# Semaphore waits and issue order in the attention (phase a) and autocorrelation/expert (phase c) pipelines of the audio tower kernel

A Trainium2 kernel in raw Bass, reviewed for correctness before it was run.

## The reference

~~~python
import numpy as np
import jax
import jax.numpy as jnp
def _softmax(x, axis=-1):
    return jax.nn.softmax(x, axis=axis)
def _gelu(x):
    return jax.nn.gelu(x, approximate=True)
def _silu(x):
    return jax.nn.silu(x)
def _sigmoid(x):
    return jax.nn.sigmoid(x)
def _layernorm(x, axis=-1, eps=1e-05):
    m = jnp.mean(x, axis=axis, keepdims=True)
    v = jnp.var(x, axis=axis, keepdims=True)
    return (x - m) / jnp.sqrt(v + eps)
def _scatter_add(tgt, idx, src, axis=0):
    return tgt.at[idx].add(src)
def _segment_sum(src, seg, n):
    return jax.ops.segment_sum(src, seg, n)
kernel_name = 'mk_audio_tower_d2_tok_audfeat512_r4_5506f5'
def setup_inputs(seed: int=0):
    np.random.seed(seed)
    _w = jnp.asarray
    def _rec_inputs():
        import jax
        import jax.numpy as jnp
        _rk = jax.random.key(seed)
        x = 7.22013e-05 + 1.00017 * jax.random.normal(jax.random.fold_in(_rk, 1), (64, 375, 128), jnp.float32)
        return x
    x = _rec_inputs()
    def _L0_tok_setup():
        import jax, jax.numpy as jnp
        import numpy as np
        D_MODEL = 128
        N_HEADS = 4
        EPS = 1e-05
        def _layernorm(x, g, b):
            m = jnp.mean(x, axis=-1, keepdims=True)
            v = jnp.mean((x - m) ** 2, axis=-1, keepdims=True)
            return (x - m) * jax.lax.rsqrt(v + EPS) * g + b
        key = jax.random.key(seed)
        ks = jax.random.split(key, 12)
        B, S, d, H = (4, 1024, D_MODEL, N_HEADS)
        s = 1.0 / np.sqrt(d)
        inp = {'X': jax.random.normal(ks[0], (B, S, d), dtype=jnp.float32), 'rseq': 128, 'g1': jnp.ones((d,), jnp.float32), 'b1': jnp.zeros((d,), jnp.float32), 'Wq': jax.random.normal(ks[1], (H, d, d), jnp.float32) * s, 'bq': jnp.zeros((H, d), jnp.float32), 'Wk': jax.random.normal(ks[2], (H, d, d), jnp.float32) * s, 'bk': jnp.zeros((H, d), jnp.float32), 'Wv': jax.random.normal(ks[3], (H, d, d), jnp.float32) * s, 'bv': jnp.zeros((H, d), jnp.float32), 'Wo': jax.random.normal(ks[4], (H * d, d), jnp.float32) / np.sqrt(H * d), 'bo': jnp.zeros((d,), jnp.float32), 'g2': jnp.ones((d,), jnp.float32), 'b2': jnp.zeros((d,), jnp.float32), 'Wf': jax.random.normal(ks[5], (d, d), jnp.float32) * s, 'bf': jnp.zeros((d,), jnp.float32)}
        return inp
    _L0_tok_all = _L0_tok_setup()
    _L0_tok_in = {k: v for k, v in _L0_tok_all.items() if k in ('g1', 'b1', 'Wq', 'bq', 'Wk', 'bk', 'Wv', 'bv', 'Wo', 'bo', 'g2', 'b2', 'Wf', 'bf')}
    del _L0_tok_all
    def _L0_attn_setup():
        import math
        import jax, jax.numpy as jnp
        import numpy as np
        FACTOR = 1
        key = jax.random.key(seed)
        k1, k2 = jax.random.split(key, 2)
        B, T, D = (8, 1024, 128)
        x = jax.random.normal(k1, (B, T, D), dtype=jnp.float32)
        W = jax.random.normal(k2, (D, D), dtype=jnp.float32) / math.sqrt(D)
        b = jnp.zeros((D,), dtype=jnp.float32)
        return {'x': x, 'W': W, 'b': b}
    _L0_attn_all = _L0_attn_setup()
    _L0_attn_in = {k: v for k, v in _L0_attn_all.items() if k in ('W', 'b')}
    del _L0_attn_all
    def _L0_ffn_setup():
        import jax, jax.numpy as jnp
        import numpy as np
        B, C, IN_LEN, OUT_LEN, E, TOP_K, N_I = (1, 2048, 128, 128, 8, 2, 16)
        key = jax.random.key(seed)
        ks = jax.random.split(key, 8)
        w = lambda k, shape, sc=0.02: jax.random.normal(k, shape, dtype=jnp.float32) * sc
        return {'x': jax.random.normal(ks[0], (B, C, IN_LEN), dtype=jnp.float32), 'Ins_tk': jax.random.normal(ks[1], (B, N_I, OUT_LEN), dtype=jnp.float32), 'gate_w': w(ks[2], (IN_LEN, E)), 'expert_w': w(ks[3], (E, IN_LEN, OUT_LEN)), 'expert_b': jnp.zeros((E, OUT_LEN), dtype=jnp.float32), 'gamma_w': w(ks[4], (E, OUT_LEN)), 'beta_w': w(ks[5], (E, OUT_LEN, OUT_LEN)), 'rmod_w': w(ks[6], (OUT_LEN, E))}
    _L0_ffn_all = _L0_ffn_setup()
    _L0_ffn_in = {k: v for k, v in _L0_ffn_all.items() if k in ('Ins_tk', 'gate_w', 'expert_w', 'expert_b', 'gamma_w', 'beta_w', 'rmod_w')}
    del _L0_ffn_all
    def _L1_attn_setup():
        import jax, jax.numpy as jnp
        import numpy as np
        key = jax.random.key(seed)
        x = jax.random.normal(key, (8, 512, 128), dtype=jnp.float32)
        return {'x': x}
    _L1_attn_all = _L1_attn_setup()
    _L1_attn_in = {k: v for k, v in _L1_attn_all.items() if k in ()}
    del _L1_attn_all
    def _L1_ffn_setup():
        import jax, jax.numpy as jnp
        import numpy as np
        B, L, H, E, F, C = (8, 2048, 128, 8, 256, 2)
        key = jax.random.key(seed)
        ks = jax.random.split(key, 4)
        x = jax.random.normal(ks[0], (B, L, H), jnp.float32)
        Wg = jax.random.normal(ks[1], (H, E), jnp.float32) * H ** (-0.5)
        W1 = jax.random.normal(ks[2], (E, H, F), jnp.float32) * H ** (-0.5)
        b1 = jnp.zeros((E, F), jnp.float32)
        W2 = jax.random.normal(ks[3], (E, F, H), jnp.float32) * F ** (-0.5)
        b2 = jnp.zeros((E, H), jnp.float32)
        return {'x': x, 'Wg': Wg, 'W1': W1, 'b1': b1, 'W2': W2, 'b2': b2}
    _L1_ffn_all = _L1_ffn_setup()
    _L1_ffn_in = {k: v for k, v in _L1_ffn_all.items() if k in ('Wg', 'W1', 'b1', 'W2', 'b2')}
    del _L1_ffn_all
    return {'x': x, 'L0_tok_g1': _L0_tok_in['g1'], 'L0_tok_b1': _L0_tok_in['b1'], 'L0_tok_Wq': _L0_tok_in['Wq'], 'L0_tok_bq': _L0_tok_in['bq'], 'L0_tok_Wk': _L0_tok_in['Wk'], 'L0_tok_bk': _L0_tok_in['bk'], 'L0_tok_Wv': _L0_tok_in['Wv'], 'L0_tok_bv': _L0_tok_in['bv'], 'L0_tok_Wo': _L0_tok_in['Wo'], 'L0_tok_bo': _L0_tok_in['bo'], 'L0_tok_g2': _L0_tok_in['g2'], 'L0_tok_b2': _L0_tok_in['b2'], 'L0_tok_Wf': _L0_tok_in['Wf'], 'L0_tok_bf': _L0_tok_in['bf'], 'L0_attn_W': _L0_attn_in['W'], 'L0_attn_b': _L0_attn_in['b'], 'L0_ffn_Ins_tk': _L0_ffn_in['Ins_tk'], 'L0_ffn_gate_w': _L0_ffn_in['gate_w'], 'L0_ffn_expert_w': _L0_ffn_in['expert_w'], 'L0_ffn_expert_b': _L0_ffn_in['expert_b'], 'L0_ffn_gamma_w': _L0_ffn_in['gamma_w'], 'L0_ffn_beta_w': _L0_ffn_in['beta_w'], 'L0_ffn_rmod_w': _L0_ffn_in['rmod_w'], 'L1_ffn_Wg': _L1_ffn_in['Wg'], 'L1_ffn_W1': _L1_ffn_in['W1'], 'L1_ffn_b1': _L1_ffn_in['b1'], 'L1_ffn_W2': _L1_ffn_in['W2'], 'L1_ffn_b2': _L1_ffn_in['b2']}
def reference(x, L0_tok_g1, L0_tok_b1, L0_tok_Wq, L0_tok_bq, L0_tok_Wk, L0_tok_bk, L0_tok_Wv, L0_tok_bv, L0_tok_Wo, L0_tok_bo, L0_tok_g2, L0_tok_b2, L0_tok_Wf, L0_tok_bf, L0_attn_W, L0_attn_b, L0_ffn_Ins_tk, L0_ffn_gate_w, L0_ffn_expert_w, L0_ffn_expert_b, L0_ffn_gamma_w, L0_ffn_beta_w, L0_ffn_rmod_w, L1_ffn_Wg, L1_ffn_W1, L1_ffn_b1, L1_ffn_W2, L1_ffn_b2):
    import jax
    import jax.numpy as jnp
    def _L0_tok_ref(X, rseq, g1, b1, Wq, bq, Wk, bk, Wv, bv, Wo, bo, g2, b2, Wf, bf):
        import jax, jax.numpy as jnp
        import numpy as np
        D_MODEL = 128
        N_HEADS = 4
        EPS = 1e-05
        def _layernorm(x, g, b):
            m = jnp.mean(x, axis=-1, keepdims=True)
            v = jnp.mean((x - m) ** 2, axis=-1, keepdims=True)
            return (x - m) * jax.lax.rsqrt(v + EPS) * g + b
        d = X.shape[-1]
        X1 = _layernorm(X, g1, b1)
        Xkv = X1[:, :rseq, :]
        Xq = X1[:, rseq:, :]
        Q = jnp.einsum('bqd,hde->bhqe', Xq, Wq) + bq[None, :, None, :]
        K = jnp.einsum('bkd,hde->bhke', Xkv, Wk) + bk[None, :, None, :]
        V = jnp.einsum('bkd,hde->bhke', Xkv, Wv) + bv[None, :, None, :]
        scores = jnp.einsum('bhqe,bhke->bhqk', Q, K) / d ** 0.5
        A = jax.nn.softmax(scores, axis=-1)
        Z = jnp.einsum('bhqk,bhke->bhqe', A, V)
        B, H, Qn, _ = Z.shape
        Z = Z.transpose(0, 2, 1, 3).reshape(B, Qn, H * d)
        Z = Z @ Wo + bo
        Z = Z + Xq
        Z = _layernorm(Z, g2, b2)
        return Z @ Wf + bf
    def _L0_attn_ref(x, W, b):
        import math
        import jax, jax.numpy as jnp
        import numpy as np
        FACTOR = 1
        B, T, D = x.shape
        q = x @ W + b
        qf = q.astype(jnp.float32)
        q_fft = jnp.fft.rfft(qf, axis=1)
        corr_freq = q_fft * jnp.conj(q_fft)
        corr_time = jnp.fft.irfft(corr_freq, n=T, axis=1)
        corr = corr_time.mean(axis=-1)
        topk = min(FACTOR * int(math.log2(T)), T)
        _, delays = jax.lax.top_k(corr, topk)
        idx = (jnp.arange(T)[None, None, :] + delays[:, :, None]) % T
        shifted = jnp.take_along_axis(qf[:, None, :, :], idx[..., None], axis=2)
        context = shifted.mean(axis=1)
        return context + x
    def _L0_ffn_ref(x, Ins_tk, gate_w, expert_w, expert_b, gamma_w, beta_w, rmod_w):
        import jax, jax.numpy as jnp
        import numpy as np
        B, C, IN_LEN, OUT_LEN, E, TOP_K, N_I = (1, 2048, 128, 128, 8, 2, 16)
        Bx, Cx, L = x.shape
        xf = x.reshape(-1, L)
        ins = Ins_tk[0]
        router_gamma = jnp.mean(ins @ rmod_w, axis=0)
        logits = xf @ gate_w + router_gamma
        probs = jax.nn.softmax(logits.astype(jnp.float32), axis=-1)
        rw, sel = jax.lax.top_k(probs, TOP_K)
        combine = jnp.sum(jax.nn.one_hot(sel, E, dtype=rw.dtype) * rw[..., None], axis=1)
        gam = jnp.mean(ins @ gamma_w.T, axis=0)
        bet = jnp.einsum('nh,ehd->ed', ins, beta_w) / N_I
        eo = jnp.einsum('nl,eld->end', xf, expert_w) + expert_b[:, None, :]
        mod = gam[:, None, None] * eo + bet[:, None, :]
        out = jnp.einsum('ne,end->nd', combine, mod)
        return out.reshape(Bx, Cx, OUT_LEN)
    def _L1_attn_ref(x):
        import jax, jax.numpy as jnp
        import numpy as np
        scores = jax.nn.softmax(jnp.einsum('bsd,btd->bst', x, x), axis=-1)
        return jnp.einsum('bst,btd->bsd', scores, x)
    def _L1_ffn_ref(x, Wg, W1, b1, W2, b2):
        import jax, jax.numpy as jnp
        import numpy as np
        B, L, H, E, F, C = (8, 2048, 128, 8, 256, 2)
        b, l, h = x.shape
        e = Wg.shape[1]
        k = min(max(int(l * C / e), 1), l)
        S = jax.nn.softmax(x @ Wg, axis=-1)
        St = jnp.swapaxes(S, 1, 2)
        G, I = jax.lax.top_k(St, k)
        ex = jnp.take_along_axis(x[:, None], I[..., None], axis=2)
        hmid = jax.nn.gelu(jnp.einsum('bekh,ehf->bekf', ex, W1) + b1[None, :, None, :], approximate=False)
        out = jnp.einsum('bekf,efh->bekh', hmid, W2) + b2[None, :, None, :]
        vals = G[..., None] * out
        new_x = jnp.zeros_like(x).at[jnp.arange(b)[:, None, None], I].add(vals)
        return new_x
    h = _L0_tok_ref(x, 128, L0_tok_g1, L0_tok_b1, L0_tok_Wq, L0_tok_bq, L0_tok_Wk, L0_tok_bk, L0_tok_Wv, L0_tok_bv, L0_tok_Wo, L0_tok_bo, L0_tok_g2, L0_tok_b2, L0_tok_Wf, L0_tok_bf)
    h = h + _L0_attn_ref(_layernorm(h, axis=-1), L0_attn_W, L0_attn_b)
    h = h + _L0_ffn_ref(_layernorm(h, axis=-1), L0_ffn_Ins_tk, L0_ffn_gate_w, L0_ffn_expert_w, L0_ffn_expert_b, L0_ffn_gamma_w, L0_ffn_beta_w, L0_ffn_rmod_w)
    h = h + _L1_attn_ref(_layernorm(h, axis=-1))
    h = h + _L1_ffn_ref(_layernorm(h, axis=-1), L1_ffn_Wg, L1_ffn_W1, L1_ffn_b1, L1_ffn_W2, L1_ffn_b2)
    return h
_drawn_inputs = setup_inputs
def setup_inputs(seed=0):
    import zlib
    import numpy as np
    out = dict(_drawn_inputs(seed))
    spreads = {'L0_tok_g1': (1.0, 0.2),
     'L0_tok_b1': (0.0, 0.1),
     'L0_tok_bq': (0.0, 0.1),
     'L0_tok_bk': (0.0, 0.8),
     'L0_tok_bv': (0.0, 0.1),
     'L0_tok_bo': (0.0, 0.1),
     'L0_tok_g2': (1.0, 0.2),
     'L0_tok_b2': (0.0, 0.1),
     'L0_tok_bf': (0.0, 0.1),
     'L0_attn_b': (0.0, 0.1),
     'L0_ffn_expert_b': (0.0, 0.8),
     'L1_ffn_b1': (0.0, 0.8),
     'L1_ffn_b2': (0.0, 0.549)}
    factors = {'L0_ffn_Ins_tk': 7.308,
     'L0_ffn_gate_w': 8.0,
     'L0_ffn_expert_w': 8.0,
     'L0_ffn_gamma_w': 8.0,
     'L0_ffn_beta_w': 7.581,
     'L0_ffn_rmod_w': 8.0}
    for name, (base, spread) in spreads.items():
        noise = np.random.default_rng([zlib.crc32(name.encode()), seed]).standard_normal(out[name].shape)
        drawn = base * np.exp(spread * noise) if base else spread * noise
        out[name] = jnp.asarray(drawn.astype(out[name].dtype))
    for name, factor in factors.items():
        out[name] = (out[name] * factor).astype(out[name].dtype)
    return out
~~~

## The kernel before

This version failed with a data race:

~~~text
PsumBankConflict: PSUM bank conflict (core 0): PE WRITE(bank1) and the earlier DVE READ(bank1) both use PSUM bank 1, partitions 0-31, and nothing orders them: the earlier instruction is DVE instruction #39 and engine PE is only synchronized with DVE instructions through #32. Two engines may not access one 2048-byte PSUM bank within the same 32-partition quadrant at the same time, reads included and whether or not their bytes overlap (here partitions 0-127 on DVE and 0-127 on PE): the bank is one single-ported RAM per partition and the hardware does not arbitrate. On trn2 the NEFF runs to completion and NRT reports TRAINIUM_NC_ERROR_TYPE_PSUM_COLLISION (NRT_EXEC_COMPLETED_WITH_ERR, code 1004), a colliding read can return corrupted data and a colliding Activation or DVE write is mostly dropped; measured for every pairing of a PE write, an Activation read or write and a DVE read or write in one block, clean across quadrants and across banks. Order the two with a semaphore wait, or put them on different banks. (neuron-cc's scheduler fences such pairs, in a pass concourse does not run; Tile serializes the accesses to each PSUM bank.)
Prior Instruction I-6085 : DVE TensorTensor wait:S[a_Q]>=1 out=[dt.float32@wide_set+1520:[[16384, 128], [1, 496]]] in=[dt.float32@bank1_set:[[512, 128], [1, 496]], dt.float32@cols_set+4:[[12, 128], [1, 2], [0, 248]]] op=AluOpType.add  update:S[a_Qe]++1
[cut]
~~~

Parts that the change does not touch are left out, as marked.

~~~python
from contextlib import ExitStack
import concourse.bass as bass
from concourse import mybir
F32 = mybir.dt.float32
ALU = mybir.AluOpType
ACT = mybir.ActivationFunctionType
AX = mybir.AxisListType
EPS = 1e-5
LOWEST = -3e38
TAKEN = 3e38
CHOSEN = -2e38
SHIFT = 64.0
def is_live(b, n):
    return not isinstance(b, int) or 0 <= b < n
def wait(eng, sem, value):
    if not isinstance(value, int) or value > 0:
        eng.wait_ge(sem, value)
def dma_count(b, slot, slots, per):
    if isinstance(b, int):
        return (b // slots + 1) * per
    return (b - slot) * (per // slots) + per
def walk(eng, n, lead, unroll, tail, step):
# ... lines 23 to 30 left out
def audio_tower(nc, x, tab_fwd_cos, tab_fwd_sin, tab_inv_cos, tab_inv_sin,
# ... lines 32 to 34 left out
    N, S, D = x.shape
    H = Wq.shape[0]
    T = out.shape[1]
    KV = S - T
    C = 2
    P = (T + C - 1) // C
    TP = C * P
    LAST = T - P
    NI = ins.shape[1]
    E = gate_w.shape[1]
    F = W1.shape[2]
    FC = F // D
    K = min(max(T * 2 // E, 1), T)
    DELAYS = 1
    while 2 ** (DELAYS + 1) <= T:
        DELAYS += 1
    NF = T // 2 + 1
    PAIRS = (DELAYS - 1) // 2
    assert D == 128 and KV == 128 and T % 2 == 1 and DELAYS % 2 == 1 and NF == P and N <= 128
    assert E == 8 and N % 16 == 0 or N == 24
    SCALE = float(D) ** -0.5
    EK = E * K
    NB = 4
    KB = EK // NB
    Q4 = 4
    U, LEAD, TAIL = 4, 8, 5
    UE, LEADE, TAILE = 8, 16, 9
    with ExitStack() as ctx:
        def sb(name, shape, dt=F32):
            return ctx.enter_context(nc.sbuf_tensor(name, shape, dt))
        def sem(name):
            return ctx.enter_context(nc.semaphore(name))
        bank = [ctx.enter_context(nc.psum_tensor(f"bank{i}", [128, 512], F32)) for i in range(8)]
        h = sb("h", [P, N, C, D])
        wide = sb("wide", [128, 64 * 256])
        narrow = sb("narrow", [128, 5600])
        ident = sb("ident", [128, 128])
        fwd = sb("fwd", [P, 2, C, NF])
        inv = sb("inv", [NF, 2, TP])
# ... lines 74 to 125 left out
        a_in = [sem(f"a_in{i}") for i in range(2)]
        (a_bn, a_mv, a_ve, a_rstd, a_xn, a_res0, a_res, a_T, a_xT, a_Q, a_Qe, a_K, a_Ke, a_V, a_Ve,
         a_S, a_mx, a_sub, a_exp, a_sum, a_rcp, a_An, a_AT, a_ATe, a_AV, a_y) = [
            sem(s) for s in ("a_bn a_mv a_ve a_rstd a_xn a_res0 a_res a_T a_xT a_Q a_Qe a_K a_Ke a_V a_Ve "
                             "a_S a_mx a_sub a_exp a_sum a_rcp a_An a_AT a_ATe a_AV a_y").split()]
        (b_bn, b_mv, b_ve, b_rstd, b_yn, b_T, b_ynT, b_H, b_h, b_bn2, b_mv2, b_ve2, b_rstd2, b_x, b_res,
# ... lines 132 to 134 left out
        k_mm, k_cp, k_own = sem("k_mm"), sem("k_cp"), sem("k_own")
        (c_G, c_I, c_h, c_bn, c_mv, c_ve, c_rstd, c_x, c_T, c_xT, c_L, c_lg, c_m8, c_sel, c_mr, c_sub, c_exp,
         c_sum, c_rcp, c_cu, c_c, c_CT, c_cT, c_B, c_hb, c_E, c_stt, c_act, c_add1, c_add2, c_out) = [
            sem(s) for s in ("c_G c_I c_h c_bn c_mv c_ve c_rstd c_x c_T c_xT c_L c_lg c_m8 c_sel c_mr c_sub "
                             "c_exp c_sum c_rcp c_cu c_c c_CT c_cT c_B c_hb c_E c_stt c_act c_add1 c_add2 "
                             "c_out").split()]
        (d_bn, d_mv, d_ve, d_rstd, d_x, d_T, d_xT, d_G, d_E, d_O, d_rcp, d_h, d_bn2, d_mv2, d_ve2, d_rstd2,
         d_x2, d_T2, d_xT2, d_L, d_mx, d_sub, d_exp, d_sum, d_rcp2, d_S) = [
# ... lines 143 to 174 left out
        A_QT = [piece(D, H, TP) for _ in range(2)]
        A_KT = [piece(D, H, KV) for _ in range(2)]
        A_xk = [piece(KV, D) for _ in range(2)]
        A_xq = [piece(P, C, D) for _ in range(2)]
        A_V = [piece(KV, H, D) for _ in range(4)]
        A_A = [[piece(P, H, KV) for _ in range(C)] for _ in range(2)]
        A_AT = [piece(KV, C, H, P) for _ in range(2)]
# ... lines 182 to 226 left out
        C_c = [piece(P, C, E) for _ in range(2)]
        C_cT = [piece(C * E, P) for _ in range(2)]
        C_G = [piece(NF, 2, D) for _ in range(2)]
        C_h = [piece(P, C, D) for _ in range(4)]
        C_x = [piece(P, C, D) for _ in range(2)]
        C_xT = [piece(D, TP) for _ in range(4)]
        C_t = piece(P, C, E // 2, D)
# ... lines 234 to 250 left out
        D_E = [piece(P, C, TP) for _ in range(2)]
        D_x2 = [piece(P, C, D) for _ in range(2)]
        D_xT2 = [piece(D, TP) for _ in range(2)]
        GB = 128 // E
        NG = N // GB
# ... lines 256 to 263 left out
        E_PT = [piece(KB, C, NB, P) for _ in range(8)]
# ... lines 265 to 272 left out
        E_P = [piece(P, C, E, K) for _ in range(2)]
        E_PG = [piece(P, C, E, K) for _ in range(1)]
# ... lines 275 to 330 left out
        def _(pool):
# ... lines 332 to 340 left out
            nc.gpsimd.iota(slotno[:, :], [[1, K]], base=0, channel_multiplier=0,
                           allow_small_or_imprecise_dtypes=True)
            nc.gpsimd.memset(ident[:, :], 0.0).then_inc(c_set, 1)
            pool.wait_ge(c_set, 2)
            nc.gpsimd.affine_select(out=ident[:, :], in_=ident[:, :], compare_op=ALU.not_equal, fill=1.0, base=0,
                                    pattern=[[-1, 128]], channel_multiplier=1).then_inc(c_set, 1)
            pool.wait_ge(w_prep, 16 * 10)
# ... lines 348 to 394 left out
            def phase_c(t, r):
                b = t - 1
                if is_live(b, N):
                    s = (r - 1) % 2
                    root(b, r, C_mv[s][:, :, 1], C_ve[s], C_rstd[s], c_ve, c_rstd, c_mv, c_x)
                b = t - 4
                if is_live(b, N):
                    pool.wait_ge(c_act, C * (b + 1))
                    wait(pool, c_out, b)
                    half = E // 4
                    nc.gpsimd.tensor_tensor(C_u, C_t[:, :, 0:half, :], C_t[:, :, half:, :], ALU.add)\
# ... lines 406 to 425 left out
                    for c in range(C):
                        gate = gates[:, c, E * t:E * t + E] if isinstance(t, int) else gates[:, c, bass.ds(t * E, E)]
                        nc.gpsimd.tensor_tensor(E_PG[0][:, c], E_P[s][:, c],
                                                gate.unsqueeze(2).broadcast_to([P, E, K]),
                                                ALU.mult).then_inc(e_PG, 1)
            walk(pool, N, LEADE, UE, 0, phase_e)
        @block.tensor
        def _(pe):
            mm, tr = nc.tensor.matmul, nc.tensor.transpose
            pe.wait_ge(c_set, 4)
            pe.wait_ge(w_prep, 16 * 10)
            for i in range(H):
                last = tr(bank[0][:, i * D:(i + 1) * D], wv[:, i, :], ident[:, :])
            last.then_inc(p_mm, 1)
            mm(bank[1][:, 0:1], insT, ninv, start=True, stop=True)
            tr(bank[2][:, 0:E], gam_w, ident[0:E, 0:E]).then_inc(p_mm, 1)
            pe.wait_ge(p_cp, 4)
            for i in range(H):
                mm(bank[3][0:P, 0:D], bvwide[:, i, :], wo[:, i, :], start=(i == 0), stop=(i == H - 1))
            for i in range(H):
                last = mm(bank[4][:, i * D:(i + 1) * D], wvT[:, i, :], wo[:, i, :], start=True, stop=True)
            last.then_inc(p_mm, 1)
            mm(bank[5][0:P, 0:E], inswide[:, 0:P], rmod, start=True, stop=True)
            mm(bank[5][0:C * E, 16:17], gamT.rearrange("p c e -> p (c e)"), insmean, start=True, stop=True)
            mm(bank[6][:, 0:E], inswide, gamT[:, 0, :], start=True, stop=True)
            for c in range(C):
                for e in range(E):
                    at = (c * E + e) * C * E
                    last = mm(bank[7][0:C * E, c * D:(c + 1) * D], inssel[:, at:at + C * E], beta[:, e, :],
                              start=(e == 0), stop=(e == E - 1))
            last.then_inc(p_mm, 1)
            def phase_a(t, r):
                if isinstance(t, int) and t == 0:
                    pe.wait_ge(w_main, 16 * 23)
                    pe.wait_ge(p_cp, 10)
                b = t - 2
                if is_live(b, N):
                    s = (r - 2) % 2
                    pe.wait_ge(a_xT, b + 1)
                    for i in range(H):
                        if i == 0:
                            wait(pe, a_ATe, 2 * (b - 2))
                        if i == H // 2:
                            wait(pe, a_y, b - 3)
                        last = mm(bank[1 + i // 2][:, (i % 2) * TP:(i % 2 + 1) * TP], wq[:, i, :],
                                  A_xT[s][:, KV:], start=True, stop=True)
                        if i % 2 == 1:
                            last.then_inc(a_Q, 1)
                b = t - 3
                if is_live(b, N):
                    s = (r - 3) % 2
                    pe.wait_ge(a_Qe, 2 * b + 2)
                    pe.wait_ge(a_Ke, b + 1)
                    for c in range(C):
                        wait(pe, a_sub, 2 * b + c - 1)
                        for i in range(H):
                            last = mm(bank[5 + c][0:P, i * KV:(i + 1) * KV], A_QT[s][:, i, c * P:(c + 1) * P],
                                      A_KT[s][:, i, :], start=True, stop=True)
                        last.then_inc(a_S, 1)
                b = t - 1
                if is_live(b, N):
                    s = (r - 1) % 2
                    pe.wait_ge(a_xn, b + 1)
                    wait(pe, a_xT, b)
                    tr(bank[0][:, 0:KV], A_xn[s][:, 0, :], ident[:, :])
                    for c in range(C):
                        last = tr(bank[0][:, KV + c * P:KV + (c + 1) * P], A_xn[s][0:P, 1 + c, :], ident[0:P, 0:P])
                    last.then_inc(a_T, 1)
                b = t - 4
                if is_live(b, N):
                    s = (r - 4) % 2
                    for c in range(C):
                        pe.wait_ge(a_An, 2 * b + c + 1)
                        wait(pe, a_ATe, 2 * b - 1 + c)
                        if c == 1:
                            pe.wait_ge(a_Qe, min(2 * b + 5, 2 * N) if isinstance(b, int) else 2 * b + 5)
                        for i in range(H):
                            last = tr(bank[7 if c == 0 else 1][:, i * P:(i + 1) * P], A_A[s][c][:, i, :],
                                      ident[0:P, 0:P])
                        last.then_inc(a_AT, 1)
                b = t - 5
                if is_live(b, N):
                    s = (r - 5) % 2
                    pe.wait_ge(a_ATe, 2 * b + 2)
                    pe.wait_ge(a_Ve, b + 1)
                    pe.wait_ge(a_Qe, min(2 * b + 8, 2 * N) if isinstance(b, int) else 2 * b + 8)
                    wait(pe, a_y, b)
                    for c in range(C):
# ... lines 514 to 529 left out
            def phase_b(t, r):
# ... lines 531 to 543 left out
                if is_live(b, N):
# ... lines 545 to 547 left out
                    for c in range(C):
                        last = tr(bank[0][:, c * P:(c + 1) * P], B_yn[s][:, c, :], ident[0:P, 0:P])
                    last.then_inc(b_T, 1)
                b = t - 4
# ... lines 552 to 564 left out
                    for c in range(C):
                        last = mm(bank[1][0:P, c * D:(c + 1) * D], B_ynT[s][:, c * P:(c + 1) * P], wf[:, :],
                                  start=True, stop=True)
                    last.then_inc(b_H, 1)
                b = t - 3
                if is_live(b, N):
                    s = (r - 3) % 2
                    pe.wait_ge(b_x, b + 1)
                    wait(pe, b_xT, b)
                    for c in range(C):
                        last = tr(bank[2][:, c * P:(c + 1) * P], B_x[s][:, c, :], ident[0:P, 0:P])
                    last.then_inc(b_T2, 1)
            walk(pe, N, LEAD, U, TAIL, phase_b)
            pe.wait_ge(b_P, N)
            mm(bank[5][0:N, 0:NF], power[:, :], inv[:, 0, 0:NF], start=True, stop=True).then_inc(k_mm, 1)
            pe.wait_ge(k_cp, 5)
            tr(bank[6][0:NF, 0:N], K_w, ident[0:N, 0:N]).then_inc(k_mm, 1)
            pe.wait_ge(k_cp, 6)
            mm(bank[7][0:NF, 0:N], fwd[:, 0, 0, :], K_wT, start=True, stop=True).then_inc(k_mm, 1)
            def phase_c(t, r):
                if isinstance(t, int) and t == 0:
                    pe.wait_ge(k_cp, 7)
                b = t - 1
                if is_live(b, N):
                    s = (r - 1) % 2
                    pe.wait_ge(c_G, b + 1)
                    wait(pe, c_h, b)
                    for c in range(C):
                        for k in range(2):
                            last = mm(bank[0][0:P, c * D:(c + 1) * D], inv[:, k, c * P:(c + 1) * P],
                                      C_G[s][:, k, :], start=(k == 0), stop=(k == 1))
                    last.then_inc(c_I, 1)
                b = t - 3
                if is_live(b, N):
                    s = (r - 3) % 4
                    pe.wait_ge(c_xT, b + 1)
                    wait(pe, c_lg, b)
                    for c in range(C):
                        last = mm(bank[2][0:P, c * E:(c + 1) * E], C_xT[s][:, c * P:(c + 1) * P], gatew[:, :],
                                  start=True, stop=True)
                    last.then_inc(c_L, 1)
                b = t - 4
                if is_live(b, N):
                    s = (r - 4) % 2
                    pe.wait_ge(c_c, b + 1)
                    wait(pe, c_hb, b)
                    tr(bank[7][0:C * E, 0:P], C_c[s].rearrange("p c e -> p (c e)"), ident[0:P, 0:P]).then_inc(c_CT, 1)
                    for c in range(C):
                        for k in range(2):
                            if k == 0:
                                wait(pe, c_stt, E * b - 1 + c)
                            else:
                                wait(pe, c_act, C * (b - 1) + c + 1)
                            mm(bank[3 + 2 * c + k][0:P, :], C_xT[(r - 4) % 4][:, c * P:(c + 1) * P],
                               wx[:, k * E // 2:(k + 1) * E // 2, :].rearrange("p e d -> p (e d)"),
                               start=True, stop=True).then_inc(c_E, 1)
                        if c == 0:
                            pe.wait_ge(c_cT, b + 1)
                            for cc in range(C):
                                last = mm(bank[7][0:P, 128 + cc * D:128 + (cc + 1) * D], C_cT[s], bmod[:, cc, :],
                                          start=True, stop=True)
                            last.then_inc(c_B, 1)
                b = t - 2
                if is_live(b, N):
                    s = (r - 2) % 2
                    pe.wait_ge(c_x, b + 1)
                    wait(pe, c_xT, b)
                    for c in range(C):
                        last = tr(bank[1][:, c * P:(c + 1) * P], C_x[s][:, c, :], ident[0:P, 0:P])
                    last.then_inc(c_T, 1)
            walk(pe, N, LEAD, U, TAIL, phase_c)
            def phase_d(t, r):
                if isinstance(t, int) and t == 0:
                    pe.wait_ge(c_out, N)
                b = t - 3
                if is_live(b, N):
                    s = (r - 3) % 2
                    pe.wait_ge(d_E, b + 1)
                    wait(pe, d_h, b)
                    for c in range(C):
                        for k in range(C):
                            m = P if k < C - 1 else LAST
                            last = mm(bank[2][0:P, c * (D + 1):(c + 1) * (D + 1)],
                                      D_E[s][0:m, k, c * P:(c + 1) * P], D_x[(r - 3) % 4][0:m, k, :],
                                      start=(k == 0), stop=(k == C - 1))
                    last.then_inc(d_O, 1)
                b = t - 1
                if is_live(b, N):
                    s = (r - 1) % 2
                    pe.wait_ge(d_x, b + 1)
                    wait(pe, d_xT, b)
                    for c in range(C):
                        last = tr(bank[0][:, c * P:(c + 1) * P], D_x[(r - 1) % 4][:, c, 0:D], ident[0:P, 0:P])
                    last.then_inc(d_T, 1)
                b = t - 5
                if is_live(b, N):
                    s = (r - 5) % 2
                    pe.wait_ge(d_xT2, b + 1)
                    wait(pe, d_sub, b)
                    for c in range(C):
                        last = mm(bank[4][0:P, c * E:(c + 1) * E], D_xT2[s][:, c * P:(c + 1) * P], wg[:, :],
                                  start=True, stop=True)
                    last.then_inc(d_L, 1)
                b = t - 2
                if is_live(b, N):
                    s = (r - 2) % 2
                    pe.wait_ge(d_xT, b + 1)
                    wait(pe, d_E, b)
                    for c in range(C):
                        last = mm(bank[1][0:P, c * TP:(c + 1) * TP], D_xT[s][:, c * P:(c + 1) * P], D_xT[s],
                                  start=True, stop=True)
                    last.then_inc(d_G, 1)
                b = t - 4
                if is_live(b, N):
# ... lines 679 to 681 left out
                    for c in range(C):
                        last = tr(bank[3][:, c * P:(c + 1) * P], D_x2[s][:, c, :], ident[0:P, 0:P])
                    last.then_inc(d_T2, 1)
            walk(pe, N, LEAD, U, TAIL, phase_d)
            pe.wait_ge(d_S, N)
            for g in range(NG):
# ... lines 688 to 690 left out
                for c in range(C):
                    last = tr(bank[g % 2][0:rows_g, c * P:(c + 1) * P], gates[:, c, g * 128:g * 128 + rows_g],
                              ident[0:P, 0:P])
                last.then_inc(t_mm, 1)
            for g in range(NG):
# ... lines 696 to 699 left out
                for c in range(C):
                    last = tr(bank[2 + g % 2][0:P, c * 128:c * 128 + rows_g], T_id[g % 2][0:rows_g, c * P:(c + 1) * P],
                              ident[0:rows_g, 0:rows_g])
                last.then_inc(t_mm2, 1)
            def phase_e(t, r):
# ... lines 705 to 707 left out
                if is_live(b, N):
# ... lines 709 to 712 left out
                    for k in range(NB):
                        last = tr(bank[6][0:KB, k * D:(k + 1) * D],
                                  E_vt[q][:, (r - 9) % 4, 2 * k:2 * k + 2, :].rearrange("p e k -> p (e k)"),
                                  ident[:, :])
                    last.then_inc(e_VT, 1)
                q5 = t - 5 - (r - 5) % 4
# ... lines 719 to 762 left out
                if is_live(b, N):
                    for c in range(C):
                        pe.wait_ge(e_PG, C * b + c + 1)
                        wait(pe, e_PTe, C * (b - 1) + c + 1)
                        for k in range(NB):
                            last = tr(bank[1 + c][0:KB, k * P:(k + 1) * P],
                                      E_PG[0][:, c, 2 * k:2 * k + 2, :].rearrange("p e k -> p (e k)"),
                                      ident[0:P, 0:P])
                        last.then_inc(e_PT, 1)
                if live_q:
# ... lines 773 to 775 left out
        def _(act):
            fn, copy = nc.scalar.activation, nc.scalar.copy
            def phase_a(t, r):
                if isinstance(t, int) and t == 0:
# ... lines 780 to 794 left out
                if is_live(b, N):
                    s = (r - 4) % 2
                    for c in range(C):
                        act.wait_ge(a_AT, 2 * b + c + 1)
                        wait(act, a_AV, b - 1)
                        copy(A_AT[s][:, c].rearrange("p h k -> p (h k)"), bank[7 if c == 0 else 1][:, 0:H * P])\
                            .then_inc(a_ATe, 1)
                b = t - 2
                if is_live(b, N):
                    act.wait_ge(a_V, b + 1)
                    wait(act, a_AV, b - 3)
                    copy(A_V[(r - 2) % 4].rearrange("p h d -> p (h d)"), bank[4][:, :]).then_inc(a_Ve, 1)
            walk(act, N, LEAD, U, TAIL, phase_a)
            def phase_b(t, r):
                if isinstance(t, int) and t == 0:
                    act.wait_ge(a_y, N)
                b = t - 1
                if is_live(b, N):
                    s = (r - 1) % 2
                    act.wait_ge(b_T, b + 1)
                    wait(act, b_H, b - 1)
                    fn(B_ynT[s], bank[0][:, 0:TP], ACT.Identity, bias=cols[:, 3:4], scale=cols[:, 2:3])\
                        .then_inc(b_ynT, 1)
                b = t - 3
                if is_live(b, N):
                    s = (r - 3) % 2
                    act.wait_ge(b_T2, b + 1)
                    wait(act, b_Q, b - 1)
                    copy(B_xT[s], bank[2][:, 0:TP]).then_inc(b_xT, 1)
                b = t - 5
                if is_live(b, N):
                    s = (r - 5) % 2
                    act.wait_ge(b_F, b + 1)
                    copy(spectra[:, b].rearrange("p r d -> p (r d)"), bank[4][0:NF, 0:2 * D])
                    wait(act, b_P, b - 1)
                    wait(act, b_pw, b)
                    fn(B_junk, bank[4][0:NF, 0:2 * D], ACT.Square, accum_out=B_pw[s]).then_inc(b_pw, 1)
            walk(act, N, LEAD, U, TAIL, phase_b)
            def phase_c(t, r):
                if isinstance(t, int) and t == 0:
                    act.wait_ge(k_cp, 7)
                if is_live(t, N):
                    s = r % 2
                    wait(act, c_I, t - 1)
                    factor = wfreq[:, t:t + 1] if isinstance(t, int) else wfreq[:, bass.ds(t, 1)]
                    fn(C_G[s], spectra[:, t], ACT.Copy, scale=factor).then_inc(c_G, 1)
                b = t - 3
                if is_live(b, N):
                    s = (r - 3) % 2
                    act.wait_ge(c_sub, b + 1)
                    fn(C_ex[s], C_ex[s], ACT.Exp).then_inc(c_exp, 1)
                b = t - 2
                if is_live(b, N):
                    act.wait_ge(c_T, b + 1)
                    wait(act, c_E, 4 * (b - 3))
                    copy(C_xT[(r - 2) % 4], bank[1][:, 0:TP]).then_inc(c_xT, 1)
                b = t - 4
                if is_live(b, N):
                    s = (r - 4) % 2
                    act.wait_ge(c_CT, b + 1)
                    wait(act, c_B, b - 1)
                    copy(C_cT[s], bank[7][0:C * E, 0:P]).then_inc(c_cT, 1)
                    wait(act, c_add1, b)
                    for c in range(C):
                        act.wait_ge(c_E, 4 * b + 2 * c + 2)
                        for e in range(E // 2):
                            last = fn(C_t[:, c, e, :], bank[4 + 2 * c][0:P, e * D:(e + 1) * D], ACT.Copy,
                                      scale=C_c[s][:, c, E // 2 + e:E // 2 + e + 1])
                        last.then_inc(c_act, 1)
            walk(act, N, LEAD, U, TAIL, phase_c)
            def phase_d(t, r):
                if isinstance(t, int) and t == 0:
                    act.wait_ge(c_out, N)
                b = t - 2
                if is_live(b, N):
                    s = (r - 2) % 2
                    act.wait_ge(d_G, b + 1)
                    wait(act, d_O, b - 1)
                    fn(D_E[s].rearrange("p c k -> p (c k)"), bank[1][0:P, 0:C * TP], ACT.Exp,
                       bias=mshift[0:P, :]).then_inc(d_E, 1)
                b = t - 1
                if is_live(b, N):
                    s = (r - 1) % 2
                    act.wait_ge(d_T, b + 1)
                    wait(act, d_G, b - 1)
                    copy(D_xT[s], bank[0][:, 0:TP]).then_inc(d_xT, 1)
                b = t - 4
                if is_live(b, N):
                    s = (r - 4) % 2
                    act.wait_ge(d_T2, b + 1)
                    wait(act, d_L, b - 1)
                    copy(D_xT2[s], bank[3][:, 0:TP]).then_inc(d_xT2, 1)
                b = t - 5
                if is_live(b, N):
                    s = (r - 5) % 2
                    act.wait_ge(d_sub, b + 1)
                    fn(D_lg[s], D_lg[s], ACT.Exp).then_inc(d_exp, 1)
            walk(act, N, LEAD, U, TAIL, phase_d)
            def phase_e(t, r):
                if isinstance(t, int) and t == 0:
                    act.wait_ge(t_slot, NG)
                u = t - 5
                e0 = 2 * ((r - 5) % 4)
# ... lines 898 to 906 left out
                if is_live(b, N):
                    q = ((r - 1) % 8) // 4
                    act.wait_ge(e_X, b + 1)
                    if (r - 1) % 4 == 0:
                        wait(act, e_H, 2 * (b - 4))
                    copy(E_xe[q][:, :, (r - 1) % 4, :], bank[0][:, 0:EK].rearrange("p (e k) -> p e k", e=E))\
                        .then_inc(e_xe, 1)
                if is_live(u, N):
                    gelu(1)
                if is_live(b, N):
                    wait(act, e_O, b - 7)
                    for c in range(C):
                        act.wait_ge(e_PT, C * b + c + 1)
                        copy(E_PT[(r - 1) % 8][:, c].rearrange("p n k -> p (n k)"), bank[1 + c][0:KB, 0:NB * P])\
                            .then_inc(e_PTe, 1)
            walk(act, N, LEADE, UE, TAILE, phase_e)
        @block.vector
        def _(dve):
# ... lines 925 to 936 left out
            CE = C * E
# ... lines 938 to 972 left out
            def phase_a(t, r):
# ... lines 974 to 981 left out
                if is_live(b, N):
                    s = (r - 2) % 2
                    for i in range(2):
                        dve.wait_ge(a_Q, 2 * b + i + 1)
                        wait(dve, a_S, 2 * (b - 1))
                        v.tensor_tensor(A_QT[s][:, 2 * i:2 * i + 2, :],
                                        bank[1 + i][:, 0:2 * TP].rearrange("p (h k) -> p h k", h=2),
                                        cols[:, 4 + 2 * i:6 + 2 * i].unsqueeze(2).broadcast_to([D, 2, TP]),
                                        ALU.add).then_inc(a_Qe, 1)
                b = t - 3
                if is_live(b, N):
# ... lines 993 to 1055 left out
                    dve.wait_ge(b_Q, b + 1)
                    wait(dve, b_F, b - 1)
                    v.tensor_tensor(B_q[s], bank[3][0:P, 0:C * D].rearrange("p (c d) -> p c d", c=C),
                                    barow[:, :].unsqueeze(1).broadcast_to([P, C, D]), ALU.add).then_inc(b_q, 1)
                b = t - 2
                if is_live(b, N):
                    s = (r - 2) % 2
                    wait(dve, b_T2, b - 1)
                    wait(dve, b_res, b - 1)
                    normalise(b, chunks(B_h[s]), chunks(B_x[s]), B_mv2[s], B_rstd2[s], b_rstd2, b_x)
            walk(dve, N, LEAD, U, TAIL, phase_b)
            ND = NF - 1
            dve.wait_ge(k_mm, 1)
            dve.wait_ge(b_P, N)
            v.memset(K_sel, LOWEST)
            v.memset(K_cr, LOWEST)
            v.memset(K_w, 1.0 / DELAYS).then_inc(k_cp, 1)
            dve.wait_ge(k_cp, 1)
            v.tensor_copy(K_cr[:, 0:ND], bank[5][0:N, 1:NF]).then_inc(k_cp, 1)
            dve.wait_ge(k_cp, 2)
            v.max(K_m8, K_cr).then_inc(k_cp, 1)
            dve.wait_ge(k_cp, 3)
            v.tensor_copy(K_sel[:, 0:PAIRS], K_m8[:, 0:PAIRS]).then_inc(k_cp, 1)
            dve.wait_ge(k_cp, 4)
            v.match_replace(K_mr, K_sel, K_cr, TAKEN).then_inc(k_own, 1)
            dve.wait_ge(k_own, 1)
            v.tensor_scalar(K_w[:, 1:NF], K_mr[:, 0:ND], TAKEN, 2.0 / DELAYS, ALU.is_equal, ALU.mult).then_inc(k_cp, 1)
            dve.wait_ge(k_mm, 2)
            v.tensor_copy(K_wT, bank[6][0:NF, 0:N]).then_inc(k_cp, 1)
            dve.wait_ge(k_mm, 3)
            v.tensor_copy(wfreq[:, :], bank[7][0:NF, 0:N]).then_inc(k_cp, 1)
            for s in range(2):
                v.memset(C_lg[s], LOWEST)
                v.memset(C_sel[s], LOWEST).then_inc(c_set2, 1)
            dve.wait_ge(c_set2, 2)
            dve.wait_ge(b_res, N)
            def phase_c(t, r):
                b = t - 1
                if is_live(b, N):
                    s = (r - 1) % 2
                    dve.wait_ge(c_I, b + 1)
                    v.tensor_tensor(C_h[(r - 1) % 4], bank[0][0:P, 0:C * D].rearrange("p (c d) -> p c d", c=C),
                                    h[:, b], ALU.add).then_inc(c_h, 1)
                    dve.wait_ge(c_h, b + 1)
                    stats(b, chunks(C_h[(r - 1) % 4]), C_st[s], C_mv[s], c_bn, c_mv)
                b = t - 3
                if is_live(b, N):
                    s = (r - 3) % 2
                    dve.wait_ge(c_L, b + 1)
                    v.tensor_tensor(C_lg[s][:, :, 0:E], bank[2][0:P, 0:C * E].rearrange("p (c e) -> p c e", c=C),
                                    rgrow[:, :].unsqueeze(1).broadcast_to([P, C, E]), ALU.add).then_inc(c_lg, 1)
                    dve.wait_ge(c_lg, b + 1)
                    for c in range(C):
                        last = v.max(C_m8[s][:, c, :], C_lg[s][:, c, 0:E])
                    last.then_inc(c_m8, 1)
                    dve.wait_ge(c_m8, b + 1)
                    v.tensor_tensor(C_ex[s], C_lg[s][:, :, 0:E], C_m8[s][:, :, 0:1].broadcast_to([P, C, E]),
                                    ALU.subtract).then_inc(c_sub, 1)
                    v.tensor_copy(C_sel[s][:, :, 0:2], C_m8[s][:, :, 0:2]).then_inc(c_sel, 1)
                    dve.wait_ge(c_sel, b + 1)
                    for c in range(C):
                        last = v.match_replace(C_mr[s][:, c, :], C_sel[s][:, c, :], C_lg[s][:, c, :], TAKEN)
                    last.then_inc(c_mr, 1)
                b = t - 1
                if is_live(b, N):
                    s = (r - 1) % 2
                    wait(dve, c_T, b - 1)
                    normalise(b, chunks(C_h[(r - 1) % 4]), chunks(C_x[s]), C_mv[s], C_rstd[s], c_rstd, c_x)
                b = t - 4
                if is_live(b, N):
                    s = (r - 4) % 2
                    acc = C_h[(r - 4) % 4]
                    dve.wait_ge(c_B, b + 1)
                    v.tensor_tensor(acc, bank[7][0:P, 128:128 + C * D].rearrange("p (c d) -> p c d", c=C), acc,
                                    ALU.add).then_inc(c_hb, 1)
                    dve.wait_ge(c_hb, b + 1)
                    for e in range(E // 2):
                        for c in range(C):
                            if e == 0:
                                dve.wait_ge(c_E, 4 * b + 2 * c + 1)
                            else:
                                dve.wait_ge(c_stt, E * b + 2 * e + c - 1)
                            v.scalar_tensor_tensor(out=acc[:, c, :], in0=bank[3 + 2 * c][0:P, e * D:(e + 1) * D],
                                                   scalar=C_c[s][:, c, e:e + 1], in1=acc[:, c, :],
                                                   op0=ALU.mult, op1=ALU.add).then_inc(c_stt, 1)
                b = t - 3
                if is_live(b, N):
                    s = (r - 3) % 2
                    dve.wait_ge(c_exp, b + 1)
                    dve.wait_ge(c_mr, b + 1)
                    v.tensor_reduce(C_sm[s], C_ex[s], AX.X, ALU.add).then_inc(c_sum, 1)
                    v.scalar_tensor_tensor(out=C_ex[s], in0=C_mr[s][:, :, 0:E], scalar=TAKEN, in1=C_ex[s],
                                           op0=ALU.is_equal, op1=ALU.mult).then_inc(c_cu, 1)
                    dve.wait_ge(c_sum, b + 1)
                    v.reciprocal(C_rc[s], C_sm[s]).then_inc(c_rcp, 1)
                    dve.wait_ge(c_rcp, b + 1)
                    dve.wait_ge(c_cu, b + 1)
                    wait(dve, c_CT, b - 1)
                    wait(dve, c_act, C * (b - 1))
                    v.tensor_tensor(C_c[s], C_ex[s], C_rc[s].unsqueeze(2).broadcast_to([P, C, E]), ALU.mult)\
                        .then_inc(c_c, 1)
                b = t - 4
                if is_live(b, N):
                    dve.wait_ge(c_add2, b + 1)
                    dve.wait_ge(c_stt, E * (b + 1))
                    v.tensor_tensor(h[:, b], C_h[(r - 4) % 4], C_u[:, :, 0, :], ALU.add).then_inc(c_out, 1)
            walk(dve, N, LEAD, U, TAIL, phase_c)
            dve.wait_ge(c_out, N)
            for s in range(4):
                last = v.memset(D_x[s][:, :, D:D + 1], 1.0)
            last.then_inc(c_set2, 1)
            dve.wait_ge(c_set2, 3)
            def phase_d(t, r):
                if is_live(t, N):
                    s = r % 2
                    stats(t, chunks(h[:, t]), D_st[s], D_mv[s], d_bn, d_mv)
                b = t - 3
                if is_live(b, N):
                    s = (r - 3) % 2
                    o = bank[2][0:P, 0:C * (D + 1)].rearrange("p (c d) -> p c d", c=C)
                    dve.wait_ge(d_O, b + 1)
                    v.reciprocal(D_rc[s], o[:, :, D]).then_inc(d_rcp, 1)
                    dve.wait_ge(d_rcp, b + 1)
                    for c in range(C):
                        last = v.scalar_tensor_tensor(out=h[:, b, c, :], in0=o[:, c, 0:D], scalar=D_rc[s][:, c:c + 1],
                                                      in1=h[:, b, c, :], op0=ALU.mult, op1=ALU.add)
                    last.then_inc(d_h, 1)
                    dve.wait_ge(d_h, b + 1)
                    stats(b, chunks(h[:, b]), D_st2[s], D_mv2[s], d_bn2, d_mv2)
                if is_live(t, N):
                    s = r % 2
                    wait(dve, d_T, t - 3)
                    wait(dve, d_O, t - 3)
                    normalise(t, chunks(h[:, t]), [D_x[r % 4][:, c, 0:D] for c in range(C)], D_mv[s], D_rstd[s],
                              d_rstd, d_x)
# ... lines 1191 to 1300 left out
_INS = ['L0_tok_g1', 'L0_tok_b1', 'L0_tok_Wq', 'L0_tok_bq', 'L0_tok_Wk', 'L0_tok_bk', 'L0_tok_Wv', 'L0_tok_bv',
# ... lines 1302 to 1317 left out
def kernel(**inputs):
# ... lines 1319 to 1325 left out
    def give(name, a):
        arrays[name] = a
        args.append(nc.dram_tensor(name, a.shape, _mybir.dt.from_np(a.dtype), kind="ExternalInput").ap())
# ... lines 1329 to 1335 left out
    result = nc.dram_tensor("out_0_dram", (n, t, d), _mybir.dt.float32, kind="ExternalOutput").ap()
# ... lines 1337 to 1340 left out
~~~

## The change

The change orders the reuse of PSUM banks 1 and 2 by the Q projections in phase a, so that the PE engine does not write a bank while DVE still reads the previous block from it. In phase c it issues the transpose of block t-2 ahead of the expert matmuls of block t-4 on PE, and the copy of the transposed router weights ahead of `exp` and the `C_xT` copy on ACT. It also adds DVE waits before the reuse of a `C_h` slot and before the in-place update of `C_ex`.

~~~diff
--- before.py
+++ after.py
@@ -463,10 +463,12 @@
                     s = (r - 2) % 2
                     pe.wait_ge(a_xT, b + 1)
                     for i in range(H):
                         if i == 0:
+                            wait(pe, a_Qe, 2 * b - 1)
                             wait(pe, a_ATe, 2 * (b - 2))
                         if i == H // 2:
+                            wait(pe, a_Qe, 2 * b)
                             wait(pe, a_y, b - 3)
                         last = mm(bank[1 + i // 2][:, (i % 2) * TP:(i % 2 + 1) * TP], wq[:, i, :],
                                   A_xT[s][:, KV:], start=True, stop=True)
                         if i % 2 == 1:
@@ -602,8 +604,16 @@
                     for c in range(C):
                         last = mm(bank[2][0:P, c * E:(c + 1) * E], C_xT[s][:, c * P:(c + 1) * P], gatew[:, :],
                                   start=True, stop=True)
                     last.then_inc(c_L, 1)
+                b = t - 2
+                if is_live(b, N):
+                    s = (r - 2) % 2
+                    pe.wait_ge(c_x, b + 1)
+                    wait(pe, c_xT, b)
+                    for c in range(C):
+                        last = tr(bank[1][:, c * P:(c + 1) * P], C_x[s][:, c, :], ident[0:P, 0:P])
+                    last.then_inc(c_T, 1)
                 b = t - 4
                 if is_live(b, N):
                     s = (r - 4) % 2
                     pe.wait_ge(c_c, b + 1)
@@ -623,16 +633,8 @@
                             for cc in range(C):
                                 last = mm(bank[7][0:P, 128 + cc * D:128 + (cc + 1) * D], C_cT[s], bmod[:, cc, :],
                                           start=True, stop=True)
                             last.then_inc(c_B, 1)
-                b = t - 2
-                if is_live(b, N):
-                    s = (r - 2) % 2
-                    pe.wait_ge(c_x, b + 1)
-                    wait(pe, c_xT, b)
-                    for c in range(C):
-                        last = tr(bank[1][:, c * P:(c + 1) * P], C_x[s][:, c, :], ident[0:P, 0:P])
-                    last.then_inc(c_T, 1)
             walk(pe, N, LEAD, U, TAIL, phase_c)
             def phase_d(t, r):
                 if isinstance(t, int) and t == 0:
                     pe.wait_ge(c_out, N)
@@ -837,8 +839,14 @@
                     s = r % 2
                     wait(act, c_I, t - 1)
                     factor = wfreq[:, t:t + 1] if isinstance(t, int) else wfreq[:, bass.ds(t, 1)]
                     fn(C_G[s], spectra[:, t], ACT.Copy, scale=factor).then_inc(c_G, 1)
+                b = t - 4
+                if is_live(b, N):
+                    s = (r - 4) % 2
+                    act.wait_ge(c_CT, b + 1)
+                    wait(act, c_B, b - 1)
+                    copy(C_cT[s], bank[7][0:C * E, 0:P]).then_inc(c_cT, 1)
                 b = t - 3
                 if is_live(b, N):
                     s = (r - 3) % 2
                     act.wait_ge(c_sub, b + 1)
@@ -850,11 +858,8 @@
                     copy(C_xT[(r - 2) % 4], bank[1][:, 0:TP]).then_inc(c_xT, 1)
                 b = t - 4
                 if is_live(b, N):
                     s = (r - 4) % 2
-                    act.wait_ge(c_CT, b + 1)
-                    wait(act, c_B, b - 1)
-                    copy(C_cT[s], bank[7][0:C * E, 0:P]).then_inc(c_cT, 1)
                     wait(act, c_add1, b)
                     for c in range(C):
                         act.wait_ge(c_E, 4 * b + 2 * c + 2)
                         for e in range(E // 2):
@@ -1093,8 +1098,9 @@
                 b = t - 1
                 if is_live(b, N):
                     s = (r - 1) % 2
                     dve.wait_ge(c_I, b + 1)
+                    wait(dve, c_out, b - 3)
                     v.tensor_tensor(C_h[(r - 1) % 4], bank[0][0:P, 0:C * D].rearrange("p (c d) -> p c d", c=C),
                                     h[:, b], ALU.add).then_inc(c_h, 1)
                     dve.wait_ge(c_h, b + 1)
                     stats(b, chunks(C_h[(r - 1) % 4]), C_st[s], C_mv[s], c_bn, c_mv)
@@ -1143,11 +1149,11 @@
                     s = (r - 3) % 2
                     dve.wait_ge(c_exp, b + 1)
                     dve.wait_ge(c_mr, b + 1)
                     v.tensor_reduce(C_sm[s], C_ex[s], AX.X, ALU.add).then_inc(c_sum, 1)
+                    dve.wait_ge(c_sum, b + 1)
                     v.scalar_tensor_tensor(out=C_ex[s], in0=C_mr[s][:, :, 0:E], scalar=TAKEN, in1=C_ex[s],
                                            op0=ALU.is_equal, op1=ALU.mult).then_inc(c_cu, 1)
-                    dve.wait_ge(c_sum, b + 1)
                     v.reciprocal(C_rc[s], C_sm[s]).then_inc(c_rcp, 1)
                     dve.wait_ge(c_rcp, b + 1)
                     dve.wait_ge(c_cu, b + 1)
                     wait(dve, c_CT, b - 1)
~~~

## The check

The check is the build for the chip, then a run in the instruction-level simulator with its race detector on. The run must end, and the outputs must be finite and agree with the reference within bounds. The ways it can end:

A. it passes
B. a data race: two accesses to the same memory (SBUF, PSUM or DRAM) that nothing orders, a PSUM bank conflict among them
C. a semaphore race: a wait that different increments can meet, or an increment or clear that is not ordered with a wait and can change what the wait sees
D. deadlock or hang: instructions wait on each other for ever, whether the build finds the cycle, the simulator stops, or the run times out
E. NaN or inf turns up in an output or on the way
F. wrong values: finite, but they differ from the reference by more than the check allows
G. a read of memory that was never written or still holds another tile's data, or an access out of bounds
H. the build refuses the kernel: no space, an operand or instruction that the hardware rules do not allow, or a check of the builder such as low-precision accumulation
I. the chip stops the program with an error

## The review, before the run

**Phase a, bank 1 (the reported conflict).** PE writes Q heads 0 and 1 of block b. DVE reads them and raises `a_Qe` to 2b+1. The new `wait(pe, a_Qe, 2 * b - 1)` is exactly block b-1's bank 1 read. For bank 2, `wait(pe, a_Qe, 2 * b)` is block b-1's second read. At b=0 the values are -1 and 0, so both waits are skipped.

The other user of bank 1 is the c=1 transpose of A. When Q(t-2) issues, the last such transpose was block t-5, and `a_ATe >= 2*(b-2)` covers its ACT copy. In the opposite direction, `2*b+5` covers Q(t-2) before AT(t-4) writes. In steady state those later waits already implied the new ones. Only the early trips, where AT and AV are not live, lacked them, which matches the report. DVE does Q(t-3) in trip t-1, so no cycle is added.

**Phase c, deadlock trace at trip t.**
- PE order is I(t-1), L(t-3), T(t-2), then CT/E/B(t-4).
- ACT order is G(t), cT(t-4), exp(t-3), xT(t-2), act(t-4).
- PE stops inside the t-4 block on `c_cT`. ACT reaches that copy after only `c_I >= t-1` (PE trip t-1) and `c_CT` (just issued). `c_B >= b-1` is older.
- T(t-2) needs `c_x` from DVE trip t-1. CT(t-4) needs `c_c` from DVE trip t-1, which needs `c_exp(t-4)` from ACT trip t-1.
- ACT's xT(t-2) needs T(t-2), now ahead of the block that waits for ACT. With only one of the two moves a cycle could remain; with both there is none.
- Pool's add of t-5 needs `c_act` from ACT trip t-1, and its root of t-1 follows. DVE's normalise(t-1) can proceed.

**Phase c, banks.**
- Bank 0: `wait(pe, c_h, b)`. Bank 1: `wait(pe, c_xT, b)`. Bank 2: `wait(pe, c_lg, b)`.
- Banks 3 and 5: `c_stt >= E*b-1+c`. The last c=0 read is the seventh of eight, count 8b-1; for c=1 it is 8b. Correct.
- Banks 4 and 6: `c_act >= C*(b-1)+c+1`. Correct.
- Bank 7: CT waits `c_hb >= b`; B waits `c_cT`; DVE reads after `c_B`. ACT and DVE reads of this bank are ordered through PE.

**Phase c, SBUF slots.**
- `C_h` has four slots, so block b replaces b-4; `c_out >= b-3` is right and was raised in the previous DVE trip.
- `C_xT` has four slots and waits `c_E >= 4*(b-3)`. `C_x`, `C_G`, `C_c` and `C_cT` have two slots, each with a wait through block b-2.
- `C_t` is single and `c_add1 >= b` guards it. `C_u` is guarded by `c_out >= b`.
- The `c_sum` wait now stands between the reduce's read of `C_ex` and the in-place write. The reciprocal still follows that wait.

The Trainium skill's VectorE page says that the engine's drain does not make a same-engine read-after-write safe. The chains through `c_lg`, `c_m8`, `c_sel`, `c_mr`, `c_rcp` and `c_cu` all carry waits.

**Loop edges.** With N=64, LEAD=8 and U=4, the dynamic trips plausibly cover 8..63 and the static tail 64..68. Dynamic b is then at least 3 and below N. The clamps to `2 * N` serve the tail. Each semaphore discussed in phase c is raised by one engine.

**Phase d.** `d_h`, `d_xT`, `d_E` and `d_sub` cover banks 2, 0, 1 and 4. The engine orders give no cycle. Entry waits on `c_out >= N`, which implies that the ACT and Pool work is done.

**Numerics.** Only order and waits change. The shifted exponent peaks near exp(64), which is finite in fp32. No shape or layout changes.

**Least trusted.** The previous run stopped early in phase a, so nothing after it has been exercised by the race detector. The K and V writes of phase a, much of phase b and most of phase e are not shown. An early-trip bank wait missing there would be the same kind of fault, and token selection could also differ near ties.

Chances: A 48%, B 21%, C 3%, D 10%, E 2%, F 10%, G 3%, H 2%, I 1%.

Forecast: A

## The result

The version passed the check.

## Why

The one earlier run shown decides the bank 1 point. Its message names a DVE add that waits `S[a_Q]>=1` and raises `a_Qe`. With `dve.wait_ge(a_Q, 2 * b + i + 1)`, that is b=0, i=0, the first read of bank 1.

In PE code order, the only bank 1 writes shown after it and before the next wait on `a_Qe` are those of Q for b=1, in trip t=3. They come before the score block's `pe.wait_ge(a_Qe, 2 * b + 2)`. The new `wait(pe, a_Qe, 2 * b - 1)` gives 1 there, which is exactly that read.

For bank 2, `wait(pe, a_Qe, 2 * b)` asks for the second read of block b-1. In later trips the waits `2 * b + 5` and `2 * b + 8`, taken one trip earlier, reach the same counts. They are live from b=3 for bank 1 and b=4 for bank 2. By the lines shown, the old code could therefore have had a hole only at b=1, 2 for bank 1 and at b=1, 2, 3 for bank 2.

A value of `2 * b - 2` would leave the conflict at b=1, where the wait is skipped. A value of `2 * b + 1` would make PE wait for DVE to read a block that PE has not yet written, and it would hang.

Phase c held a cycle in the old order, by reading; no run shown exercised it, since the earlier one failed in phase a. At t=4 PE would stand in block 0 at `pe.wait_ge(c_cT, b + 1)`, with the transpose of block 2 after it in code. ACT would stand at `act.wait_ge(c_T, b + 1)` for block 2, with the copy that raises `c_cT` for block 0 after it. Each would wait for something the other had still to issue.

Now PE issues the transpose of t-2 first, and ACT makes the `C_cT` copy before `exp` and the `C_xT` copy. PE's remaining waits for that transpose are `c_x`, raised in DVE's trip t-1, and `c_xT >= b`, raised in ACT's trip t-1.

Bank 7 stays ordered. PE waits for `c_hb` of block b-1 before the new transpose. ACT reads after `c_CT`, PE writes the product after `c_cT`, and DVE reads after `c_B`. The earlier ACT copy keeps `wait(act, c_B, b - 1)`, which frees the two-slot `C_cT`.

`C_h` has four slots, so block b replaces b-4, and `wait(dve, c_out, b - 3)` asks for that block's final add, the last DVE step of the previous trip. With `b - 2`, at t=4 (b=3) DVE would wait for `c_out` of block 0, which it raises only at the end of that same trip. That would hang.

`dve.wait_ge(c_sum, b + 1)` now stands between the reduce that reads `C_ex` and the operation that overwrites it. The reciprocal still follows the wait.

The pass shows that the whole set suffices for the check. It does not show which parts were needed. The last two waits order a read before a later write on one engine, and no run above says whether the detector would have objected without them. The pass also covers the parts of phases a, b, d and e not discussed here, without explaining them line by line.

## On a chip

No chip run is shown. The Trainium skill's page on ScalarE says that the hardware `exp` comes from fitted cubics and was measured up to 165 ULP off, so top-k choices near a tie could differ from those in the reference. Timing on the chip is also left open; the pass rests on the waits in the code.

## The review in hindsight

The forecast was right. The step that decided it was the count of each new wait against the read that it must follow, together with the phase c trace in the engines' code order. It also saw rightly that the phase a waits matter only on early trips.

One sentence was not worked out: "With only one of the two moves a cycle could remain". By the lines shown, either move alone breaks the cycle.

With only the PE move, the transpose of t-2 no longer sits behind `c_cT`, so ACT gets past the `C_xT` copy to the `C_cT` copy. With only the ACT move, the `C_cT` copy no longer sits behind `c_T`, so PE gets through its t-4 block, whose other waits are for work of earlier trips. Neither half was run alone. The slip does not touch the conclusion.

The review also never spelled out the old cycle, which is the clearest reason for the reorder.

## What to carry to other kernels

When a software-pipelined kernel guards a PSUM bank only through waits that belong to later stages, count the first few trips, where those stages are not yet live; the conflict above fell there. When two engines exchange data in both directions within one trip, write down both code orders and check that the two cannot both stand at waits, each with its increment behind the other's wait. For each wait on slot reuse, work out which trip raises the count, since one more can make an engine wait for itself.
